# A change to a kernel

A Trainium2 kernel in raw Bass. Each change is traced through the code before it is run; then its result is given, and at the end why.

## The inputs

From the reference program:

~~~python
kernel_name = 'mk_adaln_ffn_d2_seqx_r8_b864f3'
~~~

The reference program's inputs, by name, type and shape:

~~~text
x: float32 [32, 128, 128]
cond_1024: float32 [32, 128]
L0_cond_W_z: float32 [128, 128]
L0_cond_U_z: float32 [128, 128]
L0_cond_C_z: float32 [128, 128]
L0_cond_b_z: float32 [128]
L0_cond_W_r: float32 [128, 128]
L0_cond_U_r: float32 [128, 128]
L0_cond_C_r: float32 [128, 128]
L0_cond_b_r: float32 [128]
L0_cond_W: float32 [128, 128]
L0_cond_U: float32 [128, 128]
L0_cond_C: float32 [128, 128]
L0_cond_b: float32 [128]
L0_ffn_rW: float32 [128, 8]
L0_ffn_rb: float32 [8]
L0_ffn_W1: float32 [8, 128, 512]
L0_ffn_b1: float32 [8, 512]
L0_ffn_W2: float32 [8, 512, 128]
L0_ffn_b2: float32 [8, 128]
L0_ffn_sW1: float32 [2, 128, 512]
L0_ffn_sb1: float32 [2, 512]
L0_ffn_sW2: float32 [2, 512, 128]
L0_ffn_sb2: float32 [2, 128]
L1_cond_Wq1: float32 [128, 128]
L1_cond_bq1: float32 [128]
L1_cond_Wq2: float32 [128, 128]
L1_cond_bq2: float32 [128]
L1_cond_Wk1: float32 [128, 128]
L1_cond_bk1: float32 [128]
L1_cond_Wk2: float32 [128, 128]
L1_cond_bk2: float32 [128]
L1_cond_Wv: float32 [256, 128]
L1_cond_bv: float32 [128]
L1_cond_alpha: float32 []
L1_ffn_wg: float32 [128, 8]
L1_ffn_fc1_w: float32 [8, 512, 128]
L1_ffn_fc1_b: float32 [8, 512]
L1_ffn_fc2_w: float32 [8, 512, 128]
L1_ffn_fc2_b: float32 [8, 128]
L1_ffn_ln_gamma: float32 [128]
L1_ffn_ln_beta: float32 [128]
~~~

## The kernel

This version passes the check below. Parts that the changes do not touch are left out, as marked.

~~~python
from contextlib import ExitStack
import numpy as np
import concourse.bass as bass
from concourse import mybir
F32 = mybir.dt.float32
F32R = mybir.dt.float32r
U32 = mybir.dt.uint32
ALU = mybir.AluOpType
ACT = mybir.ActivationFunctionType
AX = mybir.AxisListType
P = 128
B, T = 32, 128
N = B * T
H = 512
HB = H // P
E = 8
NSH = 2
NE0 = E + NSH
TOPK = 2
STEPS = 8
CH = STEPS * B
NCH = N // CH
CT = CH // P
# ... lines 24 to 35 left out
def atleast(eng, sem, value):
    if isinstance(value, int) and value <= 0:
        return
    eng.wait_ge(sem, value)
DENSE = (0, 1, NCH - 1)
GROUPS = ((2, 9), (9, NCH - 1))
SPARSE = tuple(range(GROUPS[0][0], GROUPS[1][1]))
GMAX = max(b - a for a, b in GROUPS)
def group_of(c):
    return next(g for g, (a, b) in enumerate(GROUPS) if a <= c < b)
REG = [(b - a) * CH for a, b in GROUPS]
DYN = [(TOPK * r - 1) // CH for r in REG]
GROUP_AT = [0, E * REG[0]]
MOE_ROWS = E * sum(REG)
OUT_ROWS = [(E + n) * CH for n in DYN]
HEADS = CH
def job_order(n):
# ... lines 53 to 59 stand in the diff
JOBS = [(g, kind, i) for g in range(2) for kind, i in job_order(DYN[g])]
NJG = E + DYN[0]
NJ = len(JOBS)
DYN_JOBS = [j for j in range(NJ) if JOBS[j][1] == "d"]
BEHIND = 5
def shared_units(c):
    return [("s", c, q) for q in range(NSH * HB)]
def job_units(first, last):
    return [("m", j, hb) for j in range(first, last) for hb in range(HB)]
# ... lines 69 to 82 stand in the diff
LAST_UNITS = job_units(NJG, NJ) + shared_units(NCH - 2) + shared_units(NCH - 1) + dense_units(NCH - 1)
# ... lines 84 to 90 stand in the diff
            for units, h0, h1 in stretches(c):
                for k, u in enumerate(units):
                    in_half[h0 + k * (h1 - h0) // len(units)].append(u)
            for hf in range(2 * STEPS):
                self.scan[s] = (c * STEPS + hf // 2, hf % 2)
# ... lines 96 to 106 stand in the diff
        while nxt < len(self.units):
            if self.first_slot[nxt] + BEHIND <= at:
                self.second[at] = nxt
                nxt += 1
            at += 1
        self.n = at + 8
        second_slot = {u: t for t, u in self.second.items()}
        self.sums, self.sum_of = [], {}
        for u, (kind, a, q) in enumerate(self.units):
            if kind != "s" and q % HB == 0 or q == 0:
                self.sums.append((kind, a, q // HB if kind == "d" else 0))
            self.sum_of[u] = len(self.sums) - 1
        self.sum_ends = {second_slot[u] + 1: self.sum_of[u] for u in range(len(self.units)) if self.is_last(u)}
        self.cols, self.back = {}, {}
        self.job_first = {a: u for u, (kind, a, q) in enumerate(self.units) if kind == "m" and q == 0}
        for j, u in self.job_first.items():
            self.cols[self.first_slot[u] - 4] = j
            self.back[second_slot[u + HB - 1] + 3] = j
        self.mix = {}
        start = self.slot_of(NCH, 0)
        for c in SPARSE:
# ... lines 128 to 134 stand in the diff
    def slot_of(self, c, hf):
        return next(s for s, x in self.chunk_half.items() if x == (c, hf))
    def is_last(self, u):
        kind, a, q = self.units[u]
        return q == NSH * HB - 1 if kind == "s" else q % HB == HB - 1
    def is_first(self, u):
        kind, a, q = self.units[u]
        return q == 0 if kind == "s" else q % HB == 0
PLAN = Slots()
# ... lines 144 to 150 stand in the diff
    for s in range(PLAN.n):
        if s in PLAN.cols:
            out.append(("t", PLAN.cols[s]))
        if s in PLAN.first:
            out.append(("u", PLAN.first[s]))
    return out
W1_TURNS = w1_turns()
W1_TURN = {x: v for v, x in enumerate(W1_TURNS)}
def events(s):
    return PLAN.chunk_half.get(s, (None, None))
def sessions():
    out = [("x", 0), ("cond", 0)]
    for s in range(PLAN.n):
        c, hf = events(s)
        if c is not None:
            if c == 0 and hf == 2:
                out.append(("vec", 0))
            if c >= 1 and hf == 1:
# ... lines 169 to 177 stand in the diff
        if s - 1 in PLAN.mix:
            out.append(("mix", PLAN.mix[s - 1]))
    return out
SESSIONS = sessions()
# ... lines 182 to 187 stand in the diff
GATE_DELTA, GATE_MASKS, GATE_STEPS = CT + 1, 4 + 2 * CT, 6 + 2 * CT
RANK_STEPS, TABLE_STEPS, OUT_STEPS = 4, 18, 18
def build(nc, d, out):
    with ExitStack() as ctx:
# ... lines 192 to 195 left out
        bank = [ctx.enter_context(nc.psum_tensor(f"bank{i}", [P, 512], F32)) for i in range(8)]
        w_dram = nc.dram_tensor("w_dram", (len(DENSE), E, CH), F32, kind="Internal").ap()
# ... lines 198 to 205 left out
        iota8 = sb("iota8", [P, E])
# ... lines 207 to 229 left out
        def dispatch(gp, last_slot, g, par, before):
            gp.wait_ge(hs_ready, (g + 1) * 16)
            gp.wait_ge(pos_ready, g + 1)
            gp.tensor_tensor(touched[:, par:par + 1], iota8[:, 0:1], iota8[:, 0:1], ALU.add).then_inc(touch, 1)
            for j in range(GRP):
                if j == GRP // 2 and not (isinstance(g, int) and g == NG - 1):
                    atleast(gp, sent_rows[1 - par], 16 * GRP * TOPK * before)
                    gp.wait_ge(hid_kept, (g + 2) * 16)
                    gp.tensor_tensor(touched[:, 2:3], iota8[:, 0:1], iota8[:, 0:1], ALU.add).then_inc(hs_free, 1)
# ... lines 239 to 256 left out
def phase_scan(nc, d, m):
    bank, ident, identr, vecs, vecT = m["bank"], m["ident"], m["identr"], m["vecs"], m["vecT"]
    condT, xT, x1T, wide, w_hi, w_lo, raw, hs = (m[k] for k in ("condT", "xT", "x1T", "wide", "w_hi", "w_lo", "raw", "hs"))
    iota8, g_f, g_hi, g_lo, alphaT = (m[k] for k in ("iota8", "g_f", "g_hi", "g_lo", "alphaT"))
# ... lines 261 to 263 left out
    with ExitStack() as ctx:
        def sb(name, shape, dt=F32):
            return ctx.enter_context(nc.sbuf_tensor(name, shape, dt))
        def sem(name):
            m["scan_sems"].append(nc.alloc_semaphore(name=name))
# ... lines 269 to 278 left out
        x_hi = sb("x_hi", [P, CH], F32R)
        x_lo = sb("x_lo", [P, CH], F32R)
# ... lines 281 to 306 left out
        run = [sb(f"run0_{g}", [P, E]) for g in range(2)]
        loc = sb("loc0", [P, CT * E])
        sel = sb("sel0", [P, CT * 2 * E])
        ranks = sb("ranks", [P, GMAX * CT * 2])
        later = sb("later", [P, 4 * E])
        far = [sb(f"far{i}", [P, GMAX * CT * 2]) for i in range(3)]
        posf = sb("posf", [P, CT * 2])
        pos_all = sb("pos_all", [P, len(SPARSE) * CT * 2], U32)
        out_all = sb("out_all", [P, len(SPARSE) * CT * 2], U32)
        steps_k = sb("steps_k", [P, GMAX - 1])
        tiles_j = sb("tiles_j", [P, DYN[0]])
        more_k = sb("more_k", [P, E * (GMAX - 1)])
        ext = [sb(f"ext{i}", [P, 2 * E]) for i in range(4)]
# ... lines 320 to 322 left out
        limit_t = sb("limit_t", [P, DYN[0]])
        tile_row = [sb(f"tile_row{g}", [P, DYN[g]], U32) for g in range(2)]
        tile_e = [sb(f"tile_e{g}", [P, DYN[g]], U32) for g in range(2)]
# ... lines 326 to 336 left out
        hrow = [raw[0][:, i * CH:(i + 1) * CH] for i in range(2)]
# ... lines 338 to 352 left out
        xt_acc = sem("xt_acc"); x_kept = sem("x_kept"); x_split = sem("x_split"); prefilled = sem("prefilled")
        r_acc = sem("r_acc"); r_tanh = sem("r_tanh"); z_acc = sem("z_acc"); z_tanh = sem("z_tanh"); rh_ready = sem("rh_ready")
        kept_ready = sem("kept_ready"); hh_acc = sem("hh_acc"); hh_tanh = sem("hh_tanh"); zhh_ready = sem("zhh_ready")
        h_ready = sem("h_ready"); h_split = sem("h_split")
        h1_done = sem("h1_done0"); hidden_done = sem("hidden_done"); hi_ready = sem("hi_ready"); lo_done = sem("lo_done0")
# ... lines 358 to 363 left out
        hrow_acc = sem("hrow_acc"); hrow_ready = sem("hrow_ready"); rank_acc = sem("rank_acc0"); rank_step = sem("rank_step"); rank_seen = sem("rank_seen")
        place_ready = sem("place_ready"); table_step = sem("table_step"); table_ready = sem("table_ready"); tiles_ready = sem("tiles_ready")
        sent_h = [sem(f"sent_h{i}") for i in range(2)]
# ... lines 367 to 369 left out
        small_bank = bank[7]
        xt_cols = small_bank[:, CH:2 * CH]
        x1T_tb = x1T[:].rearrange("p (b t) -> p t b", b=B)
        zeros = dw2_lo[1][:].bitcast(F32)[:, 0:2 * P]
        def half(a, k):
# ... lines 375 to 393 left out
        def v3(a, w):
            return a[:].rearrange("p (k e) -> p k e", e=w)
# ... lines 396 to 400 left out
        def last_unit(kind, c):
            return max(u for u in range(NU0) if PLAN.units[u][0] == kind and PLAN.units[u][1] == c)
        def weights_of(u, layer):
            kind, a, q = PLAN.units[u]
            hb = q % HB
            if kind == "m" and JOBS[a][1] == "d":
                k = DYN_JOBS.index(a) % 2
                hi, lo = (dw1_hi[k], dw1_lo[k]) if layer == 1 else (dw2_hi[k], dw2_lo[k])
# ... lines 409 to 444 left out
        with nc.Block() as block:
# ... lines 446 to 637 left out
            def _(pe):
# ... lines 639 to 654 left out
                def scan_half(n, hf):
# ... lines 656 to 665 left out
                    else:
                        pe.wait_ge(rh_ready, n + 1)
                        pe.wait_ge(z_tanh, n + 1)
                        pe.matmul(half(bank[1], 1)[:, ts], uh[:, 2 * P:3 * P], rh[:], start=False, stop=False, skip_group_check=True).then_inc(hh_acc, 1)
# ... lines 670 to 685 left out
                def first_layer(u):
# ... lines 687 to 697 left out
                    else:
                        x_h, x_l = columns_of(a)
                        if q == 0:
                            pe.wait_ge(h_split, 2 * (a + 1))
# ... lines 702 to 707 left out
                    mm3(pe, w1_bank(turn), w_h, w_l, x_h[:], x_l[:], True, True).then_inc(h1_done, 1)
                def second_layer(u):
                    n = PLAN.sum_of[u]
                    if PLAN.is_first(u):
                        if n == 0:
                            pe.wait_ge(a1_dve, 2)
                        if n >= 2:
# ... lines 715 to 717 left out
                            else:
                                pe.wait_ge(y_read, sum(x[0] != "m" for x in PLAN.sums[:n - 1]))
# ... lines 720 to 731 left out
                def gates(c):
                    pe.wait_ge(h_ready, STEPS * (c + 1) + 1)
# ... lines 734 to 737 left out
                def turn_h(c):
# ... lines 739 to 741 left out
                    t.then_inc(hrow_acc, 1)
                def count(c):
                    pe.wait_ge(gate_step, GATE_STEPS * c + GATE_MASKS)
# ... lines 745 to 750 left out
                    t.then_inc(rank_acc, 1)
                def turn_weights(c):
                    pe.wait_ge(wt_ready, DENSE.index(c) + 1)
# ... lines 754 to 767 left out
                pe.wait_ge(x_split, 2)
                pe.transpose(small_bank[:, 0:B + 3], condr[:], ident[0:B + 3, 0:B + 3]).then_inc(setup_pe, 1)
# ... lines 770 to 775 left out
                for s in range(PLAN.n):
# ... lines 777 to 787 left out
                    if c is not None:
                        if c == 0 and hf == 2:
                            pe.wait_ge(small_in, NSMALL)
                            small_bank_free(pe, "vec", 0)
                            pe.transpose(small_bank[:, 0:NVEC], vecs[0:NVEC, :], ident[0:NVEC, 0:NVEC]).then_inc(vec_pe, 1)
# ... lines 793 to 795 left out
                            pe.matmul(bank[5][0:B, P:2 * P], condT[:], wk1, start=False, stop=True, skip_group_check=True).then_inc(a1_pe, 1)
                        if c >= 1 and hf == 1:
# ... lines 798 to 806 stand in the diff
                    if s - 1 in PLAN.mix:
                        turn_mix(PLAN.mix[s - 1])
            @block.scalar
            def _(act):
# ... lines 811 to 824 left out
                act.activation(th[:, 0:1], iota8[:, 0:1], ACT.Gelu).then_inc(gate_tanh, 1)
# ... lines 826 to 832 left out
                def scan_half(n, hf):
                    t = n % STEPS
                    ts = slice(t * B, (t + 1) * B)
                    if hf == 0:
                        act.wait_ge(r_acc, n + 1)
                        act.activation(tr[:], half(bank[0], 0)[:, ts], ACT.Tanh, scale=0.5).then_inc(r_tanh, 1)
                        act.wait_ge(z_acc, n + 1)
                        act.activation(tz[:], half(bank[1], 0)[:, ts], ACT.Tanh, scale=0.5).then_inc(z_tanh, 1)
                    else:
                        act.wait_ge(hh_acc, n + 1)
                        act.activation(hh[:], half(bank[1], 1)[:, ts], ACT.Tanh).then_inc(hh_tanh, 1)
                def keep_x(n):
                    act.wait_ge(x_split, 2 * n + 2)
# ... lines 846 to 849 left out
                    act.activation(xT[:, n * CH:(n + 1) * CH], xt_cols, ACT.Identity, bias=sbias[:]).then_inc(x_kept, 1)
                def split_weights(i):
# ... lines 852 to 857 stand in the diff
                    atleast(act, lo_done, u - 3)
                    if is_dynamic(u) and PLAN.is_first(u):
                        t = DYN_JOBS.index(PLAN.units[u][1])
# ... lines 861 to 865 left out
                def tile_sum(n):
# ... lines 867 to 870 left out
                    b_ = db[DYN_JOBS.index(j) % 4][:, HB:HB + 1] if is_dynamic(u) else vecT[:, R_B2 + JOBS[j][2]:R_B2 + JOBS[j][2] + 1]
# ... lines 872 to 874 left out
                for s in range(PLAN.n):
# ... lines 876 to 878 left out
                    if (c, hf) in PIECE_AT:
                        split_weights(PIECE_AT[(c, hf)])
                    if s - 1 in PLAN.first:
                        hidden(PLAN.first[s - 1])
                    if s in PLAN.sum_ends:
                        tile_sum(PLAN.sum_ends[s])
# ... lines 885 to 907 stand in the diff
                    dve.wait_ge(vec_step, 1)
                    dve.tensor_tensor(sbias[:], vecT[:, R_SB2:R_SB2 + 1], vecT[:, R_SB2 + 1:R_SB2 + 2], ALU.add).then_inc(vec_step, 1)
# ... lines 910 to 913 left out
                    dve.tensor_copy(b5[:, :, HB:HB + 1], vecT[:, R_B2:R_B2 + E].unsqueeze(2)).then_inc(bias5_ready, 1)
                def a1_scores():
# ... lines 916 to 922 left out
                    dve.tensor_scalar(a1[:], s1[:, 0:1].broadcast_to([B, P]), SCALE, None, ALU.mult).then_inc(a1_dve, 1)
                    dve.wait_ge(a1_dve, 4)
                    dve.tensor_reduce(s1[:, 1:2], a1[:], AX.X, ALU.max, negate=True).then_inc(a1_dve, 1)
                def scan_half(n, hf):
# ... lines 927 to 933 left out
                    else:
# ... lines 935 to 938 left out
                        dve.scalar_tensor_tensor(out=h[c % 2][:, t * B:(t + 1) * B], in0=kept[:], scalar=-0.5, in1=zhh[:], op0=ALU.mult, op1=ALU.add).then_inc(h_ready, 1)
                def split_weights(i):
                    e, k = PIECES[i]
# ... lines 942 to 955 stand in the diff
                    dve.wait_ge(h1_done, PLAN.job_first[j - 2] + HB if j >= 2 else max(last_unit("s", j), last_unit("d", j)) + 1)
                    dve.tensor_copy(xs_hi[j % 2][:], src).then_inc(cols_ready, 1)
                    dve.wait_ge(cols_ready, 2 * j + 1)
                    dve.tensor_tensor(xs_lo[j % 2][:], src, xs_hi[j % 2][:], ALU.subtract).then_inc(cols_ready, 1)
                def low_part(u):
                    dve.wait_ge(hidden_done, HIDDEN_DONE[u])
                    atleast(dve, l2_done, u - 7)
                    if not hi_on_act(u):
                        dve.tensor_copy(ghi(u), gf(u)).then_inc(hi_ready, 1)
                        dve.wait_ge(hi_ready, sum(not hi_on_act(v) for v in range(u + 1)))
                    dve.tensor_tensor(glo(u), gf(u), ghi(u), ALU.subtract).then_inc(lo_done, 1)
                def summed(n):
# ... lines 968 to 979 left out
                    n_d = DENSE.index(c)
# ... lines 981 to 989 left out
                def rows_back(j):
                    n = PLAN.sum_of[PLAN.job_first[j]]
# ... lines 992 to 999 stand in the diff
                                             op0=ALU.mult, op1=ALU.add).then_inc(lg_ready, 1)
# ... lines 1001 to 1010 stand in the diff
                    dve.wait_ge(gate_step, n + 2 + 2 * CT)
                    dve.tensor_tensor(v3(mask, E), iota8[:].unsqueeze(1).broadcast_to([P, 2 * CT, E]), ixf.unsqueeze(2).broadcast_to([P, 2 * CT, E]), ALU.is_equal).then_inc(gate_step, 1)
                    dve.wait_ge(gate_step, n + 3 + 2 * CT)
                    m4 = mask.rearrange("p (k q e) -> p k q e", q=2, e=E)
                    dve.tensor_tensor(v3(mask_b, E), m4[:, :, 0, :], m4[:, :, 1, :], ALU.add).then_inc(gate_step, 1)
                def gate_b(c):
                    n = GATE_STEPS * c + GATE_MASKS
                    dve.wait_ge(gate_tanh, c + 2)
                    p2 = pw[:, c * CT * 2:(c + 1) * CT * 2].rearrange("p (k q) -> p k q", q=2)
                    dve.tensor_scalar(p2[:, :, 0:1], th[:].unsqueeze(2), 0.5, 0.5, ALU.mult, ALU.add).then_inc(gate_step, 1)
                    dve.tensor_scalar(p2[:, :, 1:2], th[:].unsqueeze(2), -0.5, 0.5, ALU.mult, ALU.add).then_inc(gate_step, 1)
                    if c in SPARSE:
                        return
                    dve.wait_ge(gate_step, n + 2)
                    mask = of_chunk(masks, c, CT * 2 * E)
                    dve.tensor_tensor(v3(sel, E), v3(mask, E), pw[:, c * CT * 2:(c + 1) * CT * 2].unsqueeze(2).broadcast_to([P, 2 * CT, E]), ALU.mult).then_inc(dense_step, 1)
                    dve.wait_ge(dense_step, DENSE.index(c) + 1)
# ... lines 1028 to 1134 stand in the diff
                    for k in range(CT):
                        i = (c * CT + k) * TOPK
                        y0, y1 = (yg[n % 2][:, (k * TOPK + q) * P:(k * TOPK + q + 1) * P] for q in range(2))
# ... lines 1138 to 1142 left out
                        t = dve.scalar_tensor_tensor(out=y0, in0=y1, scalar=pw[:, i + 1:i + 2], in1=y0, op0=ALU.mult, op1=ALU.add)
                    t.then_inc(weighed, 1)
                def finish(c, part, done, k):
# ... lines 1146 to 1152 stand in the diff
                dve.tensor_scalar(uh[:, 0:2 * P], uh[:, 0:2 * P], 0.5, None, ALU.mult).then_inc(setup_dve, 1)
                dve.tensor_scalar(uh[:, 2 * P:3 * P], uh[:, 2 * P:3 * P], 0.25, None, ALU.mult).then_inc(setup_dve, 1)
# ... lines 1155 to 1158 left out
                dve.tensor_tensor(wx_lo[:], wx, wx_hi[:], ALU.subtract).then_inc(setup_dve, 1)
# ... lines 1160 to 1165 left out
                dve.tensor_tensor(vb_lo[:], vb[:], vb_hi[:], ALU.subtract).then_inc(setup_dve, 1)
                for g in range(2):
                    dve.memset(run[g][:], 0.0).then_inc(run_zero, 1)
                for i in range(4):
                    dve.memset(ext[i][:, 0:E], 0.0).then_inc(run_zero, 1)
                dve.wait_ge(const_ready, 2)
                dve.tensor_copy(lowtri_b[:], lowtri[:]).then_inc(run_zero, 1)
                dve.tensor_scalar(ones_b[:], lowtri[:], 0.0, 1.0, ALU.mult, ALU.add).then_inc(run_zero, 1)
                for s in range(PLAN.n):
# ... lines 1175 to 1188 stand in the diff
                        if kind == "d" and e == E - 1:
                            dve.wait_ge(dense_added, (E - 1) * (DENSE.index(a) + 1))
# ... lines 1191 to 1194 left out
                    if c is not None:
                        if c == 0 and hf == 3:
                            vectors()
# ... lines 1198 to 1214 stand in the diff
                        k = PLAN.mix[s - 2]
                        dve.wait_ge(mix_acc, SPARSE.index(k) + 1)
                        dve.wait_ge(y_read, SHARED_SEEN[k])
                        finish(k, small_bank[:, 0:CH], mixed, 1)
def phase_attention(nc, d, m):
    bank, ident, identr, vecT = m["bank"], m["ident"], m["identr"], m["vecT"]
    condT, xT, x1T, wide, alphaT, iota8 = (m[k] for k in ("condT", "xT", "x1T", "wide", "alphaT", "iota8"))
# ... lines 1222 to 1228 left out
    TE = TOPK * E
    ME = GRP * TE
    BF16 = mybir.dt.bfloat16
    with ExitStack() as ctx:
# ... lines 1233 to 1260 left out
        mask = sb("mask", [P, ME], BF16)
        run = sb("run", [P, TE])
        loc = sb("loc", [P, ME]); sel = sb("sel", [P, ME])
        rank = sb("rank", [P, GRP * TOPK])
# ... lines 1265 to 1268 left out
        w_conv = sem("att_w_ready"); const_step = sem("const_step"); run_zero = sem("run_zero"); cv_acc = sem("cv_acc")
# ... lines 1270 to 1275 left out
        r_step = sem("r_step"); l_exp = sem("l_exp"); rank_acc = sem("rank_acc"); id_step = sem("id_step")
# ... lines 1277 to 1280 left out
        def v3(a, w):
            return a[:].rearrange("p (k e) -> p k e", e=w)
# ... lines 1283 to 1298 left out
        with nc.Block() as block:
            @block.sync
            def _(sp):
                sp.dma_start(xg[:], x1T[:, NX * GT:(NX + 1) * GT]).then_inc(x_in, 16)
                def turn(i, par, load):
# ... lines 1304 to 1308 left out
                    sp.dma_start(hid3[:, bass.ds(b * GRP, GRP), 0:P], v3(hg, P)).then_inc(hid_kept, 16)
# ... lines 1310 to 1341 left out
            def _(pe):
# ... lines 1343 to 1353 left out
                def turn(i, par, project, soften, attend, route):
# ... lines 1355 to 1406 left out
                    if route:
# ... lines 1408 to 1412 left out
                        for j in range(GRP - 1):
                            later = cum[:, (j + 1) * TE:ME].rearrange("p (k c) -> p k c", c=TE)
# ... lines 1415 to 1460 left out
            def _(dve):
# ... lines 1462 to 1490 left out
                def turn(i, par, project, soften, attend, route):
# ... lines 1492 to 1498 left out
                    def after(k):
                        dve.wait_ge(r_step, n + k)
# ... lines 1501 to 1605 left out
def phase_experts(nc, d, m):
# ... lines 1607 to 1618 left out
    with ExitStack() as ctx:
# ... lines 1620 to 1624 left out
        iota8 = m["iota8"]
# ... lines 1626 to 1638 left out
        h1_done = sem("h1_done"); silu_done = sem("silu_done"); lo_done = sem("lo_done"); y_done = sem("y_done")
# ... lines 1640 to 1659 left out
        with nc.Block() as block:
# ... lines 1661 to 1706 left out
            def _(pe):
# ... lines 1708 to 1724 left out
                def first(e, q, u):
# ... lines 1726 to 1807 left out
            def _(dve):
# ... lines 1809 to 1844 left out
                def turn(e, q, pair, more):
                    for u in range(NU):
# ... lines 1847 to 1854 left out
                        if more:
                            half = pair + q + 1
# ... lines 1857 to 1881 left out
def phase_norm(nc, d, m, out):
# ... lines 1883 to 1885 left out
    with ExitStack() as ctx:
# ... lines 1887 to 1907 left out
        def v3(a):
            return a[:].rearrange("p (b c) -> p b c", c=P)
# ... lines 1910 to 2027 left out
~~~

## The check

Each version is built for the chip and then run in the instruction-level simulator with its race detector on. The run must end, and the outputs must be finite and agree with the reference within bounds. A version can fail by a data race, a semaphore race, a deadlock, NaN or inf, wrong values, a read of memory that it has not written, or a refusal by the build. The simulator fills memory that was never written with NaN and refuses most reads of bytes that still belong to an earlier tile.

## Change 1, to the kernel above

~~~diff
--- before.py
+++ after.py
@@ -53,7 +53,7 @@
     out, k = [], 0
     for e in range(E):
         out.append(("s", e))
-        while k < n * (e + 1) // E:
+        while k < (n * e // E if e < E - 1 else n):
             out.append(("d", k))
             k += 1
     return out
@@ -69,14 +69,12 @@
 def dense_units(c):
     return [("d", c, q) for q in range(E * HB)]
 EARLY = dense_units(0) + dense_units(1)
-JOBS_UPTO = {10: 2, 11: 5, 12: 8, 13: 11, 14: 14, 15: 17, 16: NJG}
+JOBS_UPTO = {10: 0, 11: 3, 12: 6, 13: 9, 14: 12, 15: 16, 16: NJG}
 def stretches(c):
     if c == 0:
         return []
-    if c <= 8:
-        return [(shared_units(c - 1) + EARLY[8 * (c - 1):8 * c], 2, 16)]
-    if c == 9:
-        return [(shared_units(c - 1), 2, 10), (job_units(0, 2), 11, 16)]
+    if c <= 9:
+        return [(shared_units(c - 1) + EARLY[len(EARLY) * (c - 1) // 9:len(EARLY) * c // 9], 2, 16)]
     if c < NCH - 1:
         return [(shared_units(c - 1) + job_units(JOBS_UPTO[c], JOBS_UPTO[c + 1]), 2, 16)]
     return [(job_units(JOBS_UPTO[c], JOBS_UPTO[c + 1]), 0, 16)]
@@ -84,7 +82,7 @@
 class Slots:
     def __init__(self):
         self.scan, self.first, self.chunk_half = {}, {}, {}
-        self.units, self.first_slot = [], []
+        self.units, self.first_slot, self.unit_half = [], [], []
         s = 0
         for c in range(NCH):
             in_half = [[] for _ in range(2 * STEPS)]
@@ -96,11 +94,11 @@
                 self.chunk_half[s] = (c, hf)
                 for k in range(max(1, len(in_half[hf]))):
                     if in_half[hf]:
-                        self.place(s, in_half[hf][k])
+                        self.place(s, in_half[hf][k], hf if c <= 9 else len(self.units))
                     s += 1
         for k, u in enumerate(LAST_UNITS):
             self.chunk_half[s] = (NCH, k)
-            self.place(s, u)
+            self.place(s, u, k)
             s += 1
         self.second = {}
         nxt, at = 0, 0
@@ -128,7 +126,8 @@
             k = c - GROUPS[group_of(c)][0]
             self.mix[start + (95 + 7 * k if group_of(c) else 18 + 8 * k)] = c
         self.n = max(self.n, max(self.mix) + 4)
-    def place(self, s, u):
+    def place(self, s, u, half):
+        self.unit_half.append(half)
         self.first[s] = len(self.units)
         self.units.append(u)
         self.first_slot.append(s)
@@ -144,7 +143,7 @@
 NU0 = len(PLAN.units)
 SHARED_SEEN = [sum(x[0] != "m" for x in PLAN.sums[:PLAN.sums.index(("s", c, 0)) + 1]) for c in range(NCH)]
 def hi_on_act(u):
-    return u % 2 == 0
+    return PLAN.unit_half[u] % 2 == 1
 HIDDEN_DONE = [sum(2 if hi_on_act(v) else 1 for v in range(u + 1)) for u in range(NU0)]
 def w1_turns():
     out = []
@@ -169,9 +168,9 @@
                 out.append(("gates", c - 1))
             if c - 1 in SPARSE and hf == 3:
                 out.append(("rows", c - 1))
-            if c - 1 in SPARSE and hf == 5:
+            if c - 1 in SPARSE and hf == 6:
                 out.append(("rank", c - 1))
-            if c - 1 in DENSE and hf == 5:
+            if c - 1 in DENSE and hf == 6:
                 out.append(("wt", c - 1))
             if c < NCH - 1 and hf == 9:
                 out.append(("x", c + 1))
@@ -182,6 +181,8 @@
 BEFORE = {x: SESSIONS[i - 1] for i, x in enumerate(SESSIONS) if i}
 PIECES = [(e, k) for e in range(NE0) for k in range(2)]
 PIECE_AT = {(0, 3): 0, (0, 5): 1, (0, 8): 2, (0, 12): 3} | {(1 + i // 4, (2, 4, 6, 8)[i % 4]): 4 + i for i in range(16)}
+PIECE_LOW_AT = {(c, hf + 1): i for (c, hf), i in PIECE_AT.items()}
+TABLE_AT = {(b, 8 + k): (g, k) for g, (a, b) in enumerate(GROUPS) for k in range(8)} | {(b + 1, k): (g, 8 + k) for g, (a, b) in enumerate(GROUPS) for k in range(4)}
 NSCAN, NSMALL = 13 * 16, 10 * 16
 SETUP_DVE = 12
 A1_DVE = 7
@@ -798,9 +799,9 @@
                             gates(c - 1)
                         if c - 1 in SPARSE and hf == 3:
                             turn_h(c - 1)
-                        if c - 1 in SPARSE and hf == 5:
+                        if c - 1 in SPARSE and hf == 6:
                             count(c - 1)
-                        if c - 1 in DENSE and hf == 5:
+                        if c - 1 in DENSE and hf == 6:
                             turn_weights(c - 1)
                         if c < NCH - 1 and hf == 9:
                             turn_x(c + 1)
@@ -852,6 +853,10 @@
                     e, k = PIECES[i]
                     act.wait_ge(w_in[e], 32)
                     act.activation(w_hi[:, (2 * e + k) * H:(2 * e + k + 1) * H], loaded(e)[:, k * H:(k + 1) * H], ACT.Copy).then_inc(w_hi_act, 1)
+                def rows_of_h(c):
+                    act.wait_ge(hrow_acc, SPARSE.index(c) + 1)
+                    atleast(act, sent_h[c % 2], 16 * TOPK * CT * sum(b % 2 == c % 2 for b in SPARSE if b < c))
+                    act.activation(hrow[c % 2], xt_cols, ACT.Copy).then_inc(hrow_ready, 1)
                 def hidden(u):
                     src = w1_bank(W1_TURN[("u", u)])
                     act.wait_ge(h1_done, u + 1)
@@ -885,23 +890,27 @@
                     if c is not None:
                         if c == 0 and hf == 4:
                             keep_x(0)
-                        if c < NCH - 1 and hf == 11:
+                        if c < NCH - 1 and hf == 12:
                             keep_x(c + 1)
-                        if c >= 1 and hf == 3:
+                        if c >= 1 and hf == 4:
                             act.wait_ge(gate_step, GATE_STEPS * (c - 1) + GATE_DELTA)
                             act.activation(th[:], dlt[:], ACT.Tanh, scale=0.5).then_inc(gate_tanh, 1)
-                        if c - 1 in DENSE and hf == 6:
+                        if c - 1 in SPARSE and hf == 4:
+                            rows_of_h(c - 1)
+                        if c - 1 in DENSE and hf == 7:
                             act.wait_ge(wT_acc, DENSE.index(c - 1) + 1)
                             atleast(act, w_out, 16 * DENSE.index(c - 1))
                             act.activation(wT[:], small_bank[0:E, 0:CH], ACT.Copy).then_inc(wT_ready, 1)
             @block.vector
             def _(dve):
-                def split_x(n):
-                    dve.wait_ge(xt_acc, n + 1)
-                    atleast(dve, prefilled, 3 * n)
-                    dve.tensor_copy(x_hi[:], xt_cols).then_inc(x_split, 1)
-                    dve.wait_ge(x_split, 2 * n + 1)
-                    dve.tensor_tensor(x_lo[:], xt_cols, x_hi[:], ALU.subtract).then_inc(x_split, 1)
+                def split_x(n, part):
+                    if part == 0:
+                        dve.wait_ge(xt_acc, n + 1)
+                        atleast(dve, prefilled, 3 * n)
+                        dve.tensor_copy(x_hi[:], xt_cols).then_inc(x_split, 1)
+                    else:
+                        dve.wait_ge(x_split, 2 * n + 1)
+                        dve.tensor_tensor(x_lo[:], xt_cols, x_hi[:], ALU.subtract).then_inc(x_split, 1)
                 def vectors():
                     dve.wait_ge(vec_pe, 1)
                     dve.tensor_copy(vecT[:], small_bank[:, 0:NVEC]).then_inc(vec_step, 1)
@@ -942,14 +951,16 @@
                     dve.wait_ge(w_hi_act, i + 1)
                     o = slice((2 * e + k) * H, (2 * e + k + 1) * H)
                     dve.tensor_tensor(w_lo[:, o], loaded(e)[:, k * H:(k + 1) * H], w_hi[:, o], ALU.subtract).then_inc(w_lo_dve, 1)
-                def split_h(c):
-                    dve.wait_ge(h_ready, STEPS * (c + 1) + 1)
-                    if c >= 4:
-                        dve.wait_ge(h1_done, last_unit("s", c - 2) + 1)
+                def split_h(c, part):
                     hi, lo = columns_of(c)
-                    dve.tensor_copy(hi[:], h[c % 2][:]).then_inc(h_split, 1)
-                    dve.wait_ge(h_split, 2 * c + 1)
-                    dve.tensor_tensor(lo[:], h[c % 2][:], hi[:], ALU.subtract).then_inc(h_split, 1)
+                    if part == 0:
+                        dve.wait_ge(h_ready, STEPS * (c + 1) + 1)
+                        if c >= 4:
+                            dve.wait_ge(h1_done, last_unit("s", c - 2) + 1)
+                        dve.tensor_copy(hi[:], h[c % 2][:]).then_inc(h_split, 1)
+                    else:
+                        dve.wait_ge(h_split, 2 * c + 1)
+                        dve.tensor_tensor(lo[:], h[c % 2][:], hi[:], ALU.subtract).then_inc(h_split, 1)
                 def columns(j):
                     src = w1_bank(W1_TURN[("t", j)])
                     dve.wait_ge(cols_acc, j + 1)
@@ -992,8 +1003,7 @@
                     dve.wait_ge(back_acc, j + 1)
                     atleast(dve, y_stored[j % 2], 16 * (j // 2))
                     dve.tensor_copy(yrow[j % 2], y_bank(n, 1)).then_inc(yrow_ready, 1)
-                def gate_a(c):
-                    n = GATE_STEPS * c
+                def gate_scores(c):
                     dve.wait_ge(gate_acc, c + 1)
                     for_k = small_bank[:, 0:CT * E].rearrange("p (k e) -> p k e", e=E)
                     dve.scalar_tensor_tensor(out=v3(lg, E), in0=for_k, scalar=0.5, in1=rbb[:].unsqueeze(1).broadcast_to([P, CT, E]),
@@ -1001,10 +1011,13 @@
                     dve.wait_ge(lg_ready, c + 1)
                     for k in range(CT):
                         dve.max(mx[:, k * 8:(k + 1) * 8], lg[:, k * E:(k + 1) * E]).then_inc(gate_step, 1)
-                    dve.wait_ge(gate_step, n + CT)
+                def gate_second(c):
+                    dve.wait_ge(gate_step, GATE_STEPS * c + CT)
                     dve.tensor_tensor(dlt[:].unsqueeze(2), v3(mx, 8)[:, :, 0:1], v3(mx, 8)[:, :, 1:2], ALU.subtract).then_inc(gate_step, 1)
                     for k in range(CT):
                         dve.max_index(ix[:, k * 8:(k + 1) * 8], mx[:, k * 8:(k + 1) * 8], lg[:, k * E:(k + 1) * E]).then_inc(gate_step, 1)
+                def gate_masks(c):
+                    n = GATE_STEPS * c
                     dve.wait_ge(gate_step, n + 1 + 2 * CT)
                     ixf, mask = of_chunk(ixfs, c, CT * 2), of_chunk(masks, c, CT * 2 * E)
                     dve.tensor_scalar(v3(ixf, 2), v3(ix, 8)[:, :, 0:2], 1.0, None, ALU.mult).then_inc(gate_step, 1)
@@ -1028,107 +1041,111 @@
                     atleast(dve, wT_acc, DENSE.index(c))
                     m4 = sel[:].rearrange("p (k q e) -> p k q e", q=2, e=E)
                     dve.tensor_tensor(v3(wt, E), m4[:, :, 0, :], m4[:, :, 1, :], ALU.add).then_inc(wt_ready, 1)
-                def rows_of_h(c):
-                    dve.wait_ge(hrow_acc, SPARSE.index(c) + 1)
-                    atleast(dve, sent_h[c % 2], 16 * TOPK * CT * sum(b % 2 == c % 2 for b in SPARSE if b < c))
-                    dve.tensor_copy(hrow[c % 2], xt_cols).then_inc(hrow_ready, 1)
-                def places(c):
+                def places(c, part):
                     g, at = group_of(c), SPARSE.index(c)
                     n = RANK_STEPS * at
                     ixf, mask, rank = of_chunk(ixfs, c, CT * 2), of_chunk(masks, c, CT * 2 * E), of_chunk(ranks, c, CT * 2)
-                    dve.wait_ge(rank_acc, at + 1)
-                    if at == 0:
-                        dve.wait_ge(run_zero, 2)
-                    atleast(dve, rank_seen, at)
-                    dve.tensor_tensor(v3(loc, E), small_bank[:, 0:CT * E].rearrange("p (k e) -> p k e", e=E),
-                                      run[g][:].unsqueeze(1).broadcast_to([P, CT, E]), ALU.add).then_inc(rank_step, 1)
-                    dve.wait_ge(rank_step, n + 1)
-                    dve.tensor_tensor(run[g][:], run[g][:], small_bank[:, CT * E:(CT + 1) * E], ALU.add).then_inc(rank_seen, 1)
-                    m4 = mask.rearrange("p (k q e) -> p k q e", q=2, e=E)
-                    dve.tensor_tensor(sel[:].rearrange("p (k q e) -> p k q e", q=2, e=E), m4,
-                                      v3(loc, E).unsqueeze(2).broadcast_to([P, CT, 2, E]), ALU.mult).then_inc(rank_step, 1)
-                    dve.wait_ge(rank_step, n + 2)
-                    dve.tensor_reduce(rank, v3(sel, E), AX.X, ALU.add).then_inc(rank_step, 1)
-                    dve.wait_ge(rank_step, n + 3)
-                    dve.scalar_tensor_tensor(out=posf[:], in0=ixf, scalar=float(REG[g]), in1=rank, op0=ALU.mult, op1=ALU.add).then_inc(rank_step, 1)
-                    dve.wait_ge(rank_step, n + 4)
-                    dve.tensor_scalar(pos_all[:, at * CT * 2:(at + 1) * CT * 2], posf[:], float(GROUP_AT[g] - 1), None, ALU.add).then_inc(place_ready, 1)
-                def tables(g):
-                    n, K, D, M = TABLE_STEPS * g, GROUPS[g][1] - GROUPS[g][0] - 1, DYN[g], (GROUPS[g][1] - GROUPS[g][0]) * CT * 2
+                    if part == 0:
+                        dve.wait_ge(rank_acc, at + 1)
+                        if at == 0:
+                            dve.wait_ge(run_zero, 2)
+                        atleast(dve, rank_seen, at)
+                        dve.tensor_tensor(v3(loc, E), small_bank[:, 0:CT * E].rearrange("p (k e) -> p k e", e=E),
+                                          run[g][:].unsqueeze(1).broadcast_to([P, CT, E]), ALU.add).then_inc(rank_step, 1)
+                        dve.wait_ge(rank_step, n + 1)
+                        dve.tensor_tensor(run[g][:], run[g][:], small_bank[:, CT * E:(CT + 1) * E], ALU.add).then_inc(rank_seen, 1)
+                        m4 = mask.rearrange("p (k q e) -> p k q e", q=2, e=E)
+                        dve.tensor_tensor(sel[:].rearrange("p (k q e) -> p k q e", q=2, e=E), m4,
+                                          v3(loc, E).unsqueeze(2).broadcast_to([P, CT, 2, E]), ALU.mult).then_inc(rank_step, 1)
+                    else:
+                        dve.wait_ge(rank_step, n + 2)
+                        dve.tensor_reduce(rank, v3(sel, E), AX.X, ALU.add).then_inc(rank_step, 1)
+                        dve.wait_ge(rank_step, n + 3)
+                        dve.scalar_tensor_tensor(out=posf[:], in0=ixf, scalar=float(REG[g]), in1=rank, op0=ALU.mult, op1=ALU.add).then_inc(rank_step, 1)
+                        dve.wait_ge(rank_step, n + 4)
+                        dve.tensor_scalar(pos_all[:, at * CT * 2:(at + 1) * CT * 2], posf[:], float(GROUP_AT[g] - 1), None, ALU.add).then_inc(place_ready, 1)
+                def tables(g, part):
+                    n, K, D = TABLE_STEPS * g, GROUPS[g][1] - GROUPS[g][0] - 1, DYN[g]
                     count, more, extra = run[g][:], v3(more_k[:, 0:E * K], K), ext[0][:, E:2 * E]
                     pass3, at_e, at_t = v3(passed[:, 0:D * E], E), of_e[:, 0:D], base_t[:, 0:D]
                     def after(k):
                         dve.wait_ge(table_step, n + k)
                     def per_tile(a):
                         return a.unsqueeze(1).broadcast_to([P, D, E])
-                    dve.wait_ge(rank_seen, SPARSE.index(GROUPS[g][1] - 1) + 1)
-                    dve.wait_ge(const_ready, 4)
-                    dve.tensor_tensor(more, count.unsqueeze(2).broadcast_to([P, E, K]), steps_k[:, 0:K].unsqueeze(1).broadcast_to([P, E, K]), ALU.is_gt).then_inc(table_step, 1)
-                    dve.tensor_scalar(later[:, 0:E], count, float(-CH), 0.0, ALU.add, ALU.max).then_inc(table_step, 1)
-                    after(1)
-                    dve.tensor_reduce(extra, more, AX.X, ALU.add).then_inc(table_step, 1)
-                    for i in range(3):
-                        after(3 + i)
-                        dve.tensor_tensor(ext[i + 1][:, E:2 * E], ext[i][:, E:2 * E], ext[i][:, E - (1 << i):2 * E - (1 << i)], ALU.add).then_inc(table_step, 1)
-                    after(6)
-                    dve.tensor_tensor(pass3, tiles_j[:, 0:D].unsqueeze(2).broadcast_to([P, D, E]), per_tile(ext[3][:, E:2 * E]), ALU.is_ge).then_inc(table_step, 1)
-                    after(7)
-                    dve.tensor_reduce(at_e, pass3, AX.X, ALU.add).then_inc(table_step, 1)
-                    after(8)
-                    dve.tensor_tensor(pass3, pass3, per_tile(extra), ALU.mult).then_inc(table_step, 1)
-                    dve.tensor_scalar(at_e, at_e, float(E - 1), None, ALU.min).then_inc(table_step, 1)
-                    after(9)
-                    dve.tensor_reduce(at_t, pass3, AX.X, ALU.add).then_inc(table_step, 1)
-                    after(10)
-                    dve.tensor_scalar(tile_e[g][:], at_e, 1.0, None, ALU.mult).then_inc(table_step, 1)
-                    after(11)
-                    dve.tensor_tensor(pass3, per_tile(iota8[:]), at_e.unsqueeze(2).broadcast_to([P, D, E]), ALU.is_equal).then_inc(table_step, 1)
-                    dve.tensor_tensor(at_t, tiles_j[:, 0:D], at_t, ALU.subtract).then_inc(table_step, 1)
-                    after(13)
-                    dve.tensor_tensor(pass3, pass3, per_tile(later[:, 0:E]), ALU.mult).then_inc(table_step, 1)
-                    after(14)
-                    dve.tensor_scalar(at_t, at_t, 1.0, float(CH), ALU.add, ALU.mult).then_inc(table_step, 1)
-                    after(15)
-                    dve.tensor_reduce(limit_t[:, 0:D], pass3, AX.X, ALU.add).then_inc(table_step, 1)
-                    after(17)
-                    dve.tensor_tensor(at_t, at_t, limit_t[:, 0:D], ALU.min).then_inc(table_step, 1)
-                    after(TABLE_STEPS)
-                    dve.scalar_tensor_tensor(out=tile_row[g][:], in0=at_e, scalar=float(REG[g]), in1=at_t, op0=ALU.mult, op1=ALU.add).then_inc(tiles_ready, 1)
-                    outputs(g, M)
-                def outputs(g, M):
-                    n = OUT_STEPS * g
+                    if part == 0:
+                        dve.wait_ge(rank_seen, SPARSE.index(GROUPS[g][1] - 1) + 1)
+                        dve.wait_ge(const_ready, 4)
+                        dve.tensor_tensor(more, count.unsqueeze(2).broadcast_to([P, E, K]), steps_k[:, 0:K].unsqueeze(1).broadcast_to([P, E, K]), ALU.is_gt).then_inc(table_step, 1)
+                        dve.tensor_scalar(later[:, 0:E], count, float(-CH), 0.0, ALU.add, ALU.max).then_inc(table_step, 1)
+                        after(1)
+                        dve.tensor_reduce(extra, more, AX.X, ALU.add).then_inc(table_step, 1)
+                    if part == 1:
+                        for i in range(3):
+                            after(3 + i)
+                            dve.tensor_tensor(ext[i + 1][:, E:2 * E], ext[i][:, E:2 * E], ext[i][:, E - (1 << i):2 * E - (1 << i)], ALU.add).then_inc(table_step, 1)
+                    if part == 2:
+                        after(6)
+                        dve.tensor_tensor(pass3, tiles_j[:, 0:D].unsqueeze(2).broadcast_to([P, D, E]), per_tile(ext[3][:, E:2 * E]), ALU.is_ge).then_inc(table_step, 1)
+                        after(7)
+                        dve.tensor_reduce(at_e, pass3, AX.X, ALU.add).then_inc(table_step, 1)
+                        after(8)
+                        dve.tensor_tensor(pass3, pass3, per_tile(extra), ALU.mult).then_inc(table_step, 1)
+                    if part == 3:
+                        dve.tensor_scalar(at_e, at_e, float(E - 1), None, ALU.min).then_inc(table_step, 1)
+                        after(9)
+                        dve.tensor_reduce(at_t, pass3, AX.X, ALU.add).then_inc(table_step, 1)
+                        after(10)
+                        dve.tensor_scalar(tile_e[g][:], at_e, 1.0, None, ALU.mult).then_inc(table_step, 1)
+                    if part == 4:
+                        after(11)
+                        dve.tensor_tensor(pass3, per_tile(iota8[:]), at_e.unsqueeze(2).broadcast_to([P, D, E]), ALU.is_equal).then_inc(table_step, 1)
+                        dve.tensor_tensor(at_t, tiles_j[:, 0:D], at_t, ALU.subtract).then_inc(table_step, 1)
+                        after(13)
+                        dve.tensor_tensor(pass3, pass3, per_tile(later[:, 0:E]), ALU.mult).then_inc(table_step, 1)
+                    if part == 5:
+                        after(14)
+                        dve.tensor_scalar(at_t, at_t, 1.0, float(CH), ALU.add, ALU.mult).then_inc(table_step, 1)
+                        after(15)
+                        dve.tensor_reduce(limit_t[:, 0:D], pass3, AX.X, ALU.add).then_inc(table_step, 1)
+                        after(17)
+                        dve.tensor_tensor(at_t, at_t, limit_t[:, 0:D], ALU.min).then_inc(table_step, 1)
+                        after(TABLE_STEPS)
+                        dve.scalar_tensor_tensor(out=tile_row[g][:], in0=at_e, scalar=float(REG[g]), in1=at_t, op0=ALU.mult, op1=ALU.add).then_inc(tiles_ready, 1)
+                def outputs(g, part):
+                    n, M = OUT_STEPS * g, (GROUPS[g][1] - GROUPS[g][0]) * CT * 2
                     count, extra, excl, adj, first = run[g][:], ext[0][:, E:2 * E], later[:, E:2 * E], later[:, 2 * E:3 * E], later[:, 3 * E:4 * E]
                     rank_, ixf_, mask3, mask_d3 = ranks[:, 0:M], ixfs[:, 0:M], v3(masks[:, 0:M * E], E), v3(mask_d[:, 0:M * E], E)
                     fars = [a[:, 0:M] for a in far]
                     def after(k):
                         dve.wait_ge(table_ready, n + k)
-                    dve.tensor_tensor(excl, ext[3][:, E:2 * E], extra, ALU.subtract).then_inc(table_ready, 1)
-                    dve.tensor_scalar(first, extra, float(CH), None, ALU.mult).then_inc(table_ready, 1)
-                    after(2)
-                    dve.scalar_tensor_tensor(out=excl, in0=excl, scalar=float(E - 1), in1=iota8[:], op0=ALU.add, op1=ALU.subtract).then_inc(table_ready, 1)
-                    dve.scalar_tensor_tensor(out=adj, in0=first, scalar=float(CH), in1=count, op0=ALU.add, op1=ALU.subtract).then_inc(table_ready, 1)
-                    after(4)
-                    dve.tensor_scalar(excl, excl, float(CH), None, ALU.mult).then_inc(table_ready, 1)
-                    dve.scalar_tensor_tensor(out=adj, in0=extra, scalar=0.0, in1=adj, op0=ALU.is_gt, op1=ALU.mult).then_inc(table_ready, 1)
-                    k = 6
-                    for a, b in zip(fars, (excl, adj, first)):
+                    if part == 0:
+                        dve.tensor_tensor(excl, ext[3][:, E:2 * E], extra, ALU.subtract).then_inc(table_ready, 1)
+                        dve.tensor_scalar(first, extra, float(CH), None, ALU.mult).then_inc(table_ready, 1)
+                        after(2)
+                        dve.scalar_tensor_tensor(out=excl, in0=excl, scalar=float(E - 1), in1=iota8[:], op0=ALU.add, op1=ALU.subtract).then_inc(table_ready, 1)
+                        dve.scalar_tensor_tensor(out=adj, in0=first, scalar=float(CH), in1=count, op0=ALU.add, op1=ALU.subtract).then_inc(table_ready, 1)
+                    if part == 1:
+                        after(4)
+                        dve.tensor_scalar(excl, excl, float(CH), None, ALU.mult).then_inc(table_ready, 1)
+                        dve.scalar_tensor_tensor(out=adj, in0=extra, scalar=0.0, in1=adj, op0=ALU.is_gt, op1=ALU.mult).then_inc(table_ready, 1)
+                    if 2 <= part < 5:
+                        k = 6 + 2 * (part - 2)
                         after(k)
-                        dve.tensor_tensor(mask_d3, mask3, b.unsqueeze(1).broadcast_to([P, M, E]), ALU.mult).then_inc(table_ready, 1)
+                        dve.tensor_tensor(mask_d3, mask3, (excl, adj, first)[part - 2].unsqueeze(1).broadcast_to([P, M, E]), ALU.mult).then_inc(table_ready, 1)
                         after(k + 1)
-                        dve.tensor_reduce(a, mask_d3, AX.X, ALU.add).then_inc(table_ready, 1)
-                        k += 2
-                    after(k)
-                    dve.scalar_tensor_tensor(out=fars[0], in0=rank_, scalar=float(CH), in1=fars[0], op0=ALU.is_gt, op1=ALU.mult).then_inc(table_ready, 1)
-                    dve.tensor_tensor(fars[2], rank_, fars[2], ALU.is_gt).then_inc(table_ready, 1)
-                    after(k + 2)
-                    dve.tensor_tensor(fars[1], fars[1], fars[2], ALU.mult).then_inc(table_ready, 1)
-                    dve.scalar_tensor_tensor(out=fars[0], in0=ixf_, scalar=float(CH), in1=fars[0], op0=ALU.mult, op1=ALU.add).then_inc(table_ready, 1)
-                    after(k + 4)
-                    dve.tensor_tensor(fars[0], fars[0], fars[1], ALU.add).then_inc(table_ready, 1)
-                    after(k + 5)
-                    o = SPARSE.index(GROUPS[g][0]) * CT * 2
-                    dve.scalar_tensor_tensor(out=out_all[:, o:o + M], in0=fars[0], scalar=-1.0, in1=rank_, op0=ALU.add, op1=ALU.add).then_inc(table_ready, 1)
-                    assert k + 6 == OUT_STEPS
+                        dve.tensor_reduce(fars[part - 2], mask_d3, AX.X, ALU.add).then_inc(table_ready, 1)
+                    if part == 5:
+                        after(12)
+                        dve.scalar_tensor_tensor(out=fars[0], in0=rank_, scalar=float(CH), in1=fars[0], op0=ALU.is_gt, op1=ALU.mult).then_inc(table_ready, 1)
+                        dve.tensor_tensor(fars[2], rank_, fars[2], ALU.is_gt).then_inc(table_ready, 1)
+                        after(14)
+                        dve.tensor_tensor(fars[1], fars[1], fars[2], ALU.mult).then_inc(table_ready, 1)
+                        dve.scalar_tensor_tensor(out=fars[0], in0=ixf_, scalar=float(CH), in1=fars[0], op0=ALU.mult, op1=ALU.add).then_inc(table_ready, 1)
+                        after(16)
+                        dve.tensor_tensor(fars[0], fars[0], fars[1], ALU.add).then_inc(table_ready, 1)
+                        after(17)
+                        o = SPARSE.index(GROUPS[g][0]) * CT * 2
+                        dve.scalar_tensor_tensor(out=out_all[:, o:o + M], in0=fars[0], scalar=-1.0, in1=rank_, op0=ALU.add, op1=ALU.add).then_inc(table_ready, 1)
                 def weigh(c):
                     n = SPARSE.index(c)
                     dve.wait_ge(yg_in[n % 2], 16 * CT * TOPK * (n // 2 + 1))
@@ -1146,7 +1163,8 @@
                     dve.tensor_tensor(x1T_tb[:, c * STEPS:(c + 1) * STEPS, :], xT[:, c * CH:(c + 1) * CH].rearrange("p (t b) -> p t b", b=B),
                                       part.rearrange("p (t b) -> p t b", b=B), ALU.add).then_inc(done, k)
                 dve.memset(h[1][:, CH - B:CH], 0.0).then_inc(h_ready, 1)
-                split_x(0)
+                split_x(0, 0)
+                split_x(0, 1)
                 dve.wait_ge(setup_pe, 1)
                 dve.tensor_copy(condT[:], small_bank[:, 0:B]).then_inc(setup_dve, 1)
                 dve.tensor_copy(bcol[:], small_bank[:, B:B + 3]).then_inc(setup_dve, 1)
@@ -1175,14 +1193,14 @@
                     if s in PLAN.scan:
                         scan_half(*PLAN.scan[s])
                     c, hf = events(s)
-                    if (c, hf) in PIECE_AT:
-                        split_weights(PIECE_AT[(c, hf)])
-                    if c is not None and c >= 1 and hf == 1:
-                        split_h(c - 1)
+                    if (c, hf) in PIECE_LOW_AT:
+                        split_weights(PIECE_LOW_AT[(c, hf)])
+                    if c is not None and c >= 1 and hf < 2:
+                        split_h(c - 1, hf)
                     if s - 1 in PLAN.cols:
                         columns(PLAN.cols[s - 1])
-                    if s - 1 in PLAN.first:
-                        low_part(PLAN.first[s - 1])
+                    if s - 2 in PLAN.first:
+                        low_part(PLAN.first[s - 2])
                     if s in PLAN.sum_ends:
                         summed(PLAN.sum_ends[s])
                         kind, a, e = PLAN.sums[PLAN.sum_ends[s]]
@@ -1198,17 +1216,20 @@
                         if c == 0 and hf == 7:
                             a1_scores()
                         if c >= 1 and hf == 2:
-                            gate_a(c - 1)
-                        if c - 1 in SPARSE and hf == 4:
-                            rows_of_h(c - 1)
+                            gate_scores(c - 1)
+                        if c >= 1 and hf == 3:
+                            gate_second(c - 1)
                         if c >= 1 and hf == 4:
+                            gate_masks(c - 1)
+                        if c >= 1 and hf == 5:
                             gate_b(c - 1)
-                        if c - 1 in SPARSE and hf == 6:
-                            places(c - 1)
-                            if c == GROUPS[group_of(c - 1)][1]:
-                                tables(group_of(c - 1))
-                        if c < NCH - 1 and hf == 10:
-                            split_x(c + 1)
+                        if c - 1 in SPARSE and hf in (7, 9):
+                            places(c - 1, hf > 7)
+                        if (c, hf) in TABLE_AT:
+                            g, part = TABLE_AT[(c, hf)]
+                            tables(g, part) if part < 6 else outputs(g, part - 6)
+                        if c < NCH - 1 and hf in (10, 11):
+                            split_x(c + 1, hf - 10)
                     if s in PLAN.mix:
                         weigh(PLAN.mix[s])
                     if s - 2 in PLAN.mix:
~~~

### Trace

1. Hunks in order.
- `job_order`: dynamic job k is placed after a later static job.
- `JOBS_UPTO`, `stretches`: the unit order for chunks 1 to 10; `EARLY` is cut in ninths.
- `Slots`: `unit_half`, extra argument of `place`; `hi_on_act` uses its parity.
- `sessions` and PE: `rank` and `wt` move from half 5 to 6 in `small_bank`.
- `PIECE_LOW_AT`, `TABLE_AT`: new maps for DVE work.
- ACT: `rows_of_h` arrives (`hrow`, `hrow_ready`); `keep_x`, the gate tanh and the `wT` copy move one half later.
- DVE: `split_x`, `split_h`, gates, `places`, `tables`, `outputs` are cut into parts; `low_part` runs one slot later.

2. `job_order`, n = `DYN[g]`. Group 0 has 7 chunks of CH = 256: REG = 1792, DYN = 3583//256 = 13. NCH = 16, so group 1 is (9, 15): REG = 1536, DYN = 11. For e = 0 the bound is 0; at e = 6 it is 13*6//8 = 9; at e = 7 it is 13. All 13 jobs are emitted, and NJG = 8 + 13 = 21 holds. `JOBS_UPTO` runs 0, 3, 6, 9, 12, 16, 21, and every cut is at a whole job, since `job_units` emits HB = 4 units per job. This part closes.

3. `stretches`. `dense_units` gives E*HB = 32 units, so `len(EARLY)` = 64. The cuts 64*c//9 for c = 0 to 9 are 0, 7, 14, 21, 28, 35, 42, 49, 56, 64. The old cuts were multiples of 8. Does everything downstream accept a cut that is not a multiple of HB = 4? The first cut, 7, falls inside dense expert 1, whose units are q = 4 to 7.
The global order is: `shared_units(0)`, u = 0 to 7; `("d",0,0..6)`, u = 8 to 14; `shared_units(1)`, u = 15 to 22; `("d",0,7)`, u = 23; then `("d",0,8)`, u = 24.

4. `sums` for that order. A sum opens when `kind != "s" and q % HB == 0 or q == 0`. u = 0 opens 0 = s0; u = 8 opens 1 = d0 e0; u = 12 opens 2 = d0 e1; u = 15 opens 3 = s1. At u = 23, q = 7, so q % 4 = 3 and nothing opens. Yet `self.sum_of[u] = len(self.sums) - 1` assigns 3. The last unit of expert 1 is therefore filed under shared chunk 1. u = 24 opens 4 = d0 e2.
`is_last` looks only at kind and q: u = 22 (q = 7, kind s) and u = 23 (q % 4 = 3) are both last. `sum_ends` thus holds sum 3 at two slots and never holds sum 2.

5. The same happens at the other cuts. Cut 14 splits expert 3 (12, 13 | 14, 15), cut 21 splits expert 5 (20 | 21, 22, 23), and 28 is whole. In dense chunk 1, cut 35 splits expert 0 (32 to 34 | 35), 42 splits expert 2 (40, 41 | 42, 43), 49 splits expert 4 (48 | 49 to 51), and 56 is whole. For dense chunk 0, experts 1, 3 and 5 have no ending of their own; only 0, 2, 4, 6 and 7 do.

6. What consumes this? DVE runs `summed(PLAN.sum_ends[s])`, then `kind, a, e = PLAN.sums[PLAN.sum_ends[s]]`. At the u = 23 slot this reads kind "s", a = 1, not kind "d", e = 1. For e = E - 1 it executes `dve.wait_ge(dense_added, (E - 1) * (DENSE.index(a) + 1))`, which is 7 for chunk 0. The name and factor fit one increment for each of the seven earlier experts, but the increment is in left-out lines. If it is one per dense ending, only experts 0, 2, 4 and 6 reach it: 4 < 7. The DVE queue would stop there, and every engine waiting on `h_ready` or `lo_done` would follow.

7. Can an earlier stop or race come first? `second_layer` reads `n = PLAN.sum_of[u]`, so u = 23 accumulates in sum 3's bank. The `y_read` wait printed for sum 4 is the count of non-m sums in `[:3]`, 3. Reads of 0, 1 and 3 meet it, though they are not the intended sums; sum 5 asks for 4, met by the duplicate read of 3. These counts balance because a read is doubled for each one missing.
The wait inside `summed` is left out. If it demands n + 1 finished sums, `summed(3)` at u = 22 wants 4, while s0, e0 and s1 have finished; it must wait for u = 23. `low_part(23)` at first slot + 2 precedes that, since the second slot is at least first + 5, so one unit may pass. For expert 5, three more units are needed and PE scan halves meanwhile wait on DVE scans: a still earlier stall is possible.

8. Were there no hang, the values could not be right: sum 2, holding q = 4 to 6, has no DVE ending, and q = 7 is added to the unweighted shared sum of chunk 1, which is summed twice.

9. Remaining places. `rows_of_h` on ACT reads PSUM `xt_cols` and writes SBUF, legal by the Trainium skill's PSUM page. `hrow_acc` and `sent_h` travel with it. `hrow` is in `raw[0]`; whether a late `loaded(e)` shares it with DVE's `split_weights` low part, now at `PIECE_LOW_AT`, depends on left-out `loaded`. At (3, 4) ACT writes `hrow` while piece 13's low part (e = 6) comes at (3, 5): open only if `loaded(6)` is `raw[0]`.

10. `tables`, `outputs`: `TABLE_AT` gives (2, 8) to (2, 15) and (3, 0) to (3, 3) for group 0, where a = 2 and b = 9 in `GROUPS`; but the comprehension binds `(a, b)` and keys on b, hence (9, 8) to (9, 15), (10, 0) to (10, 3). That correction matters: `places(8, 1)` is at (9, 9), and part 0 at (9, 8) waits `rank_seen`, incremented by `places(8, 0)` at (9, 7). Group 1: (15, 8) to (15, 15), then (16, 0) to (16, 3), which are `LAST_UNITS` slots with c = 16. All twelve parts run. The `after` values keep their order, and `places` of group 1 starts at c = 10, half 7, after `outputs` ends. `later` and `ext` are not rewritten between. This closes.

11. `split_x` at halves 10 and 11, then `keep_x` at 12, waits `2 * n + 2`: ordered. The parity of `hi_on_act` feeds both `HIDDEN_DONE` and the `hi_ready` sum, so those agree.

12. Weighing: the split dense sums are certain from the printed indices, and no correct result is possible. The most likely first symptom is the DVE waiting for `dense_added` 7 with only four dense endings before expert 7's, or an earlier stall in `summed`. A finite wrong result is the alternative if those unseen counts happen to balance; a race around the doubled sum is a third. A hang is forecast.

Verdict before the run: it deadlocks (chance of passing: 3 in 100).

### Result

The version deadlocked.

~~~text
DeadlockException: Deadlock detected!
simulate(): machine quiescent with 7 timeline(s) still parked — deadlock:
  Core 0: DVE waits for an instruction of its own.
  The program has branches, so an instruction said to be still to come may never run.
  Core 0: DVE is stuck at I-10099 (EventSemaphore, just before kernel.py:989): y_read (Sem159) is 2 and must be >= 3. DVE I-10100 (TensorScalarPtr, kernel.py:989) would add 1, but comes 1 instruction after this wait, on the same engine; 37 more instructions would add to it.
  Core 0: PL is stuck at I-1941 (EventSemaphore, just before kernel.py:611): hrow_ready (Sem187) is 0 and must be >= 1. ACT I-7380 (Activation, kernel.py:859) would add 1, but comes 21 instructions after I-7342, where ACT is stuck; 12 more instructions would add to it.
  Core 0: ACT is stuck at I-7342 (Activation, kernel.py:839): r_acc (Sem143) is 24 and must be >= 25. PE I-2572 (Matmult, kernel.py:662) would add 1, but comes 4 instructions after I-2567, where PE is stuck; 103 more instructions would add to it.
  Core 0: PE is stuck at I-2567 (EventSemaphore, just before kernel.py:255): y_read (Sem159) is 2 and must be >= 3. DVE I-10100 (TensorScalarPtr, kernel.py:989) would add 1, but comes 1 instruction after I-10099, where DVE is stuck; 37 more instructions would add to it.
  Core 0: SP is stuck at I-112 (DMACopy, kernel.py:451): xt_acc (Sem139) is 4 and must be >= 5. PE I-2705 (Matmult, kernel.py:645) would add 1, but comes 103 instructions after I-2567, where PE is stuck; 11 more instructions would add to it.
~~~

## Trying a fix

Steps 3 to 7 found it. DVE waits for `y_read` 3, but sum 2 has no ending, so only sums 0 and 1 were read; PE's wait for 3, likely sum 4's, then holds too. Cuts in `EARLY` need to be multiples of `HB`, repaired where they are made.

~~~diff
--- before.py
+++ after.py
@@ -75,5 +75,5 @@
         return []
     if c <= 9:
-        return [(shared_units(c - 1) + EARLY[len(EARLY) * (c - 1) // 9:len(EARLY) * c // 9], 2, 16)]
+        return [(shared_units(c - 1) + EARLY[HB * (len(EARLY) // HB * (c - 1) // 9):HB * (len(EARLY) // HB * c // 9)], 2, 16)]
     if c < NCH - 1:
         return [(shared_units(c - 1) + job_units(JOBS_UPTO[c], JOBS_UPTO[c + 1]), 2, 16)]
~~~

The cuts become 0, 4, 12, 20, 28, 32, 40, 48, 56, 64, so every expert keeps its own sum and ending. At most 16 units share a chunk, as before the change, and each needed weight piece still precedes its expert. What remains is a second fault in unseen lines: one tied to the old parity of `hi_on_act`, to `hrow` in `raw[0]`, or to moving the row copy to ACT. A pass is likely. Chance of passing: 82 in 100.

The patched version passed the check.

The pass confirms that cuts on whole experts remove the hang, and it bears out the sum bookkeeping; a chip run was not made. The patch cures the fault and keeps every part of the change; chunks 1 to 9 now take four or eight dense units each. "At most 16 units share a chunk" holds for those chunks alone: chunk 14 has 8 + 16 = 24. That weight pieces come in time rests partly on left-out lines. The DVE wait that the message reports, and the instruction after it that raises `y_read`, stand in left-out lines too; that they belong to the reading of sum 3 is inferred from the counts. "Steps 3 to 7 found it" is too wide: steps 3 to 5 found the fault, and step 7 held the `y_read` waits to be met.

## Why change 1 failed

The code decides the case: `self.sum_of[u] = len(self.sums) - 1` files a unit under the newest opened sum, so the four dense units of an expert must stay contiguous. Before the change `EARLY[8 * (c - 1):8 * c]` kept them so. A chip would hang too: the Trainium skill's PSUM page makes the VectorE queue strict FIFO, and its page on debugging hangs names unsatisfiable semaphore waits.

The trace in hindsight. The forecast of a hang was right. Steps 3 to 5 decided it; the cuts recount correctly.

Step 7 is false: "Reads of 0, 1 and 3 meet it". Sum 3 is never read and `y_read` stays at 2. "Met by the duplicate read of 3" falls with it. "These counts balance" holds only for the increments in the program, 2 + 1 + 37 = 40 for 16 shared and 24 dense sums: DVE's wait for 3 stands before the first read of sum 3. Its conditional guess that `summed(3)` wants 4 finished sums concerns a different, left-out wait, and the run does not test it: the reported wait is for 3 reads, on `y_read`.

Step 6's `dense_added` stall rested on left-out lines and is not reached. Step 1's "chunks 1 to 10" is short: `JOBS_UPTO` alters 11 to 15 as well. Its "dynamic job k is placed after a later static job" does not hold for the last two dynamic jobs of each group, which follow static job 7 in both versions.

Step 8's wrong values were not reached. Step 9's `raw[0]` doubt: the patched version keeps those lines and passes, which settles it for the simulator only.

To carry over. When a change re-cuts a unit list that is interleaved with others, and accumulation groups are identified by "the last one opened", check that no unit that opens another group can fall between two units of one group, and that every group still has exactly one ending. Here that means cuts at multiples of `HB`.
